# A change to a kernel

A Trainium2 kernel in Tile for eight cores. Each change is traced through the code before it is run; then its result is given, and at the end why.

## The inputs

From the reference program:

~~~python
kernel_name = 'mk_adj_preln_d1_adj_r2_1e0d8c'
_drawn_inputs = setup_float32
def setup_float32(seed: int=0):
    np.random.seed(seed)
    _w = jnp.asarray
    def _rec_inputs():
        import jax
        import jax.numpy as jnp
        _gk = jax.random.key(0)
        x = -0.0005207 + 1.001 * jax.random.normal(jax.random.fold_in(_gk, 1), (3327, 256), jnp.float32)
        _a = jax.random.bernoulli(jax.random.fold_in(_gk, 2), 0.00961827, (3327, 3327))
        _a = jnp.logical_or(_a, jnp.eye(3327, dtype=bool))
        _af = _a.astype(jnp.float32)
        _af = _af * jax.random.uniform(jax.random.fold_in(_gk, 3), (3327, 3327), jnp.float32, 0.05, 1)
        adj = _af
        return (x, adj)
    x, adj = _rec_inputs()
    def _L0_gnn_setup():
        import jax, jax.numpy as jnp
        import numpy as np
        N, D_IN, D_ATTN, STEPS, P_NUC, TAU = (2048, 256, 64, 2, 0.9, 1.0)
        LN_EPS = 1e-05
        def _xavier(key, shape):
            fan_in, fan_out = (shape[-2], shape[-1])
            lim = np.sqrt(6.0 / (fan_in + fan_out))
            return jax.random.uniform(key, shape, jnp.float32, -lim, lim)
        def _adj_from_feats(Xa, W1, W2, W3):
            Q = Xa @ W1
            K = Xa @ W3
            logits = Q @ W2 @ K.T / TAU
            idx = jnp.argsort(-logits, axis=1)
            vals = jnp.take_along_axis(logits, idx, axis=1)
            csum = jnp.cumsum(jax.nn.softmax(vals, axis=1), axis=1)
            k_i = jnp.sum(csum < P_NUC, axis=1) + 1
            ranks = jnp.arange(logits.shape[1])[None, :]
            keep_sorted = ranks < k_i[:, None]
            inv = jnp.argsort(idx, axis=1)
            keep = jnp.take_along_axis(keep_sorted, inv, axis=1)
            masked = jnp.where(keep, logits, -jnp.inf)
            return jax.nn.softmax(masked, axis=1)
        key = jax.random.key(0)
        ks = jax.random.split(key, 9)
        return {'X': jax.random.normal(ks[0], (N, D_IN), jnp.float32), 'S': jax.random.uniform(ks[1], (N, N), jnp.float32), 'W1': _xavier(ks[2], (D_IN, D_ATTN)), 'W2': _xavier(ks[3], (D_ATTN, D_ATTN)), 'W3': _xavier(ks[4], (D_IN, D_ATTN)), 'U1': _xavier(ks[5], (STEPS, D_IN, D_IN)), 'U2': _xavier(ks[6], (STEPS, D_IN, D_IN)), 'U3': _xavier(ks[7], (STEPS, D_IN, D_IN)), 'gamma': jnp.ones((D_IN,), jnp.float32), 'beta': jnp.zeros((D_IN,), jnp.float32)}
    _L0_gnn_all = _L0_gnn_setup()
    _L0_gnn_in = {k: v for k, v in _L0_gnn_all.items() if k in ('W1', 'W2', 'W3', 'U1', 'U2', 'U3', 'gamma', 'beta')}
    del _L0_gnn_all
    return {'x': x, 'adj': adj, 'L0_gnn_W1': _L0_gnn_in['W1'], 'L0_gnn_W2': _L0_gnn_in['W2'], 'L0_gnn_W3': _L0_gnn_in['W3'], 'L0_gnn_U1': _L0_gnn_in['U1'], 'L0_gnn_U2': _L0_gnn_in['U2'], 'L0_gnn_U3': _L0_gnn_in['U3'], 'L0_gnn_gamma': _L0_gnn_in['gamma'], 'L0_gnn_beta': _L0_gnn_in['beta']}
def setup_float32(seed=0):
    import zlib
    import numpy as np
    out = dict(_drawn_inputs(seed))
    spreads = {'L0_gnn_gamma': (1.0, 0.2), 'L0_gnn_beta': (0.0, 0.1)}
    factors = {}
    for name, (base, spread) in spreads.items():
        noise = np.random.default_rng([zlib.crc32(name.encode()), seed]).standard_normal(out[name].shape)
        drawn = base * np.exp(spread * noise) if base else spread * noise
        out[name] = jnp.asarray(drawn.astype(out[name].dtype))
    for name, factor in factors.items():
        out[name] = (out[name] * factor).astype(out[name].dtype)
    return out
def setup_inputs():
    return {k: jnp.asarray(v).astype(jnp.bfloat16) for k, v in setup_float32(0).items()}
~~~

## The kernel

This version passes the check below.

~~~python
import numpy as np
import concourse.bass as bass
from concourse import mybir
from concourse.masks import make_identity
A = mybir.AluOpType
F = mybir.ActivationFunctionType
AX = mybir.AxisListType
BF = mybir.dt.bfloat16
F16 = mybir.dt.float16
F32 = mybir.dt.float32
U32 = mybir.dt.uint32
N = 3327
NP = 3328
OWN = 416
QW = 832
D = 256
DA = 64
EPS = 1e-5
PN = 0.9
ROUNDS = 8
FA = 512
NB = 26
PIECES = ((2, 0, 13), (2, 13, 13), (3, 0, 26))
CH1, CH2 = 5120, 4096
WSCALE = 16384.0
LOGSCALE = 14 * float(np.log(2.0))
GROUPS = [list(range(8))]
QT = [(0, 128), (128, 128), (256, 128), (384, 32)]
def input_shard_spec():
    return {}
def kernel(tc, ins, outs):
    nc = tc.nc
    out = outs[0]
    x, adj = ins["x"], ins["adj"]
    W1, W2, W3 = ins["L0_gnn_W1"], ins["L0_gnn_W2"], ins["L0_gnn_W3"]
    U1, U2, U3 = ins["L0_gnn_U1"], ins["L0_gnn_U2"], ins["L0_gnn_U3"]
    gam, bet = ins["L0_gnn_gamma"], ins["L0_gnn_beta"]
    V, S, G, PE = nc.vector, nc.scalar, nc.gpsimd, nc.tensor
    flag_np = np.ones((8, 32), np.float32)
    flag_np[7, 31] = 0.0
    flags = nc.inline_tensor(flag_np, name="rowflags")
    gm_np = (np.arange(128)[:, None] % 32 == np.arange(128)[None, :] % 32).astype(np.float32)
    gmat = nc.inline_tensor(gm_np, name="gmat")
    pid = nc.sync.partition_id()
    row0 = pid * OWN
    last = nc.s_assert_le(pid * OWN + (OWN - 1) - (pid // 7), N - 1)
    with tc.sbuf_pool(name="c", bufs=1) as cp, \
         tc.sbuf_pool(name="big", bufs=1) as bp, \
         tc.sbuf_pool(name="wt", bufs=2) as wp, \
         tc.sbuf_pool(name="w", bufs=3) as sp, \
         tc.psum_pool(name="psl", bufs=2) as pl, \
         tc.psum_pool(name="pss", bufs=2) as ps, \
         tc.psum_pool(name="psa", bufs=2) as pa:
        one1 = cp.tile([1, 1], F32, name="one1")
        V.memset(one1[:], 1.0)
        warm = cp.tile([1, 1], F32, name="warm")
        S.activation(warm[:], one1[:], F.Exp)
        xo = cp.tile([128, 4, D], BF, name="xo")
        nc.sync.dma_start(out=xo[:, 0:3, :], in_=x[bass.ds(row0, 384), :].rearrange("(t p) f -> p t f", p=128))
        nc.sync.dma_start(out=xo[0:31, 3, :], in_=x[bass.ds(row0 + 384, 31), :])
        nc.sync.dma_start(out=xo[31:32, 3, :], in_=x[bass.ds(last, 1), :])
        w1 = cp.tile([128, 2, DA], BF, name="w1")
        w3 = cp.tile([128, 2, 2, DA], BF, name="w3")
        w2 = cp.tile([DA, 2, DA], BF, name="w2")
        for i in range(2):
            nc.scalar.dma_start(out=w3[:, :, i, :], in_=W3[:, :].rearrange("(k p) f -> p k f", p=128))
        nc.scalar.dma_start(out=w1[:], in_=W1[:, :].rearrange("(k p) f -> p k f", p=128))
        for i in range(2):
            nc.scalar.dma_start(out=w2[:, i, :], in_=W2[:, :])
        So = bp.tile([128, 4, NP], BF, name="So", tag="big1")
        V.memset(So[:, :, N:NP], 0.0)
        for t in range(3):
            nc.sync.dma_start(out=So[:, t, 0:N], in_=adj[bass.ds(row0 + 128 * t, 128), :])
        nc.sync.dma_start(out=So[0:31, 3, 0:N], in_=adj[bass.ds(row0 + 384, 31), :])
        nc.sync.dma_start(out=So[31:32, 3, 0:N], in_=adj[bass.ds(last, 1), :])
        flag = cp.tile([32, 1], F32, name="flag")
        nc.sync.dma_start(out=flag[:], in_=flags[bass.ds(pid, 1), :].rearrange("a p -> p a"))
        gm = cp.tile([128, 128], F32, name="gm")
        nc.sync.dma_start(out=gm[:], in_=gmat[:, :])
        u12 = cp.tile([128, 2, 2, 2, D], BF, name="u12")
        for i, U in enumerate((U1, U2)):
            for s in range(2):
                nc.sync.dma_start(out=u12[:, s, :, i, :], in_=U[s, :, :].rearrange("(k p) f -> p k f", p=128))
        u3 = cp.tile([128, 2, 2, D], BF, name="u3")
        nc.sync.dma_start(out=u3[:], in_=U3[:, :, :].rearrange("s (k p) f -> p s k f", p=128))
        gb = cp.tile([128, 2, D], BF, name="gb")
        nc.sync.dma_start(out=gb[:, 0, :], in_=gam[:].partition_broadcast(128))
        nc.sync.dma_start(out=gb[:, 1, :], in_=bet[:].partition_broadcast(128))
        idb = cp.tile([128, 128], BF, name="idb")
        idf = cp.tile([128, 128], F32, name="idf")
        make_identity(nc, idf[:])
        V.tensor_copy(idb[:], idf[:])
        idh = cp.tile([128, 128], F16, name="idh")
        G.tensor_copy(idh[:], idf[:])
        gmh = cp.tile([128, 128], F16, name="gmh")
        G.tensor_copy(gmh[:], gm[:])
        onesb = cp.tile([128, 1], BF, name="onesb")
        V.memset(onesb[:], 1.0)
        mhalf = cp.tile([128, 4], F32, name="mhalf")
        V.memset(mhalf[:], -0.5)
        snd = cp.tile([128, 4, D], BF, name="snd")
        def ln_stats(src, n):
            st = sp.tile([128, 6], F32, name="lnst")
            mv = sp.tile([128, 2], F32, name="lnmv")
            rs = sp.tile([128, 2], F32, name="lnrs")
            V.bn_stats(st[:n], src)
            V.bn_aggr(mv[:n], st[:n])
            V.tensor_scalar(rs[:n, 0:1], mv[:n, 1:2], EPS, None, A.add)
            G.tensor_tensor(rs[:n, 0:1], rs[:n, 0:1], mhalf[:n, 0:1], A.pow)
            return mv, rs
        mv4 = cp.tile([128, 4, 2], F32, name="mv4")
        V.memset(mv4[:], 1.0)
        rs4 = cp.tile([128, 2, 4], F32, name="rs4")
        for t, (o, n) in enumerate(QT):
            st = sp.tile([128, 6], F32, name="lnst")
            V.bn_stats(st[:n], xo[:n, t, :])
            V.bn_aggr(mv4[:n, t, :], st[:n])
        V.tensor_scalar(rs4[:, 0, :], mv4[:, :, 1], EPS, None, A.add)
        G.tensor_tensor(rs4[:, 0, :], rs4[:, 0, :], mhalf[:], A.pow)
        V.scalar_tensor_tensor(rs4[:, 1, :], mv4[:, :, 0], -1.0, rs4[:, 0, :], A.mult, A.mult)
        for t, (o, n) in enumerate(QT):
            if t % 2 == 0:
                S.activation(snd[:n, t, :], xo[:n, t, :], F.Relu, bias=rs4[:n, 1, t:t + 1], scale=rs4[:n, 0, t:t + 1])
            else:
                V.tensor_scalar(snd[:n, t, :], xo[:n, t, :], rs4[:n, 0, t:t + 1], rs4[:n, 1, t:t + 1], A.mult, A.add)
                V.tensor_scalar(snd[:n, t, :], snd[:n, t, :], 0.0, None, A.max)
        def transpose_feat(src, dst, pool=ps, tag="s"):
            for k in range(2):
                p = pool.tile([128, OWN], BF, name="ptr", tag=tag)
                for t, (o, n) in enumerate(QT):
                    PE.transpose(p[:, o:o + n], src(t, n)[:, 128 * k:128 * (k + 1)], idb[:n, :n])
                V.tensor_copy(dst[:, k, :], p[:])
        hT = cp.tile([128, 2, OWN], BF, name="hT")
        transpose_feat(lambda t, n: snd[:n, t, :], hT)
        def proj_k(src, sfx):
            pk = ps.tile([128, OWN], F32, name="pk", tag="s")
            for k in range(2):
                PE.matmul(pk[:], w3[:, k, :, :].rearrange("p a f -> p (a f)"), src[:, k, :], start=(k == 0), stop=(k == 1))
            kT = cp.tile([128, OWN], BF, name="kT" + sfx)
            V.tensor_copy(kT[:], pk[:])
            return kT
        def proj_q(src, sfx):
            pq = ps.tile([DA, OWN], F32, name="pq", tag="s")
            for k in range(2):
                PE.matmul(pq[:], w1[:, k, :], src[:, k, :], start=(k == 0), stop=(k == 1))
            qT = sp.tile([DA, OWN], BF, name="qT")
            S.activation(qT[:], pq[:], F.Copy)
            pq2 = ps.tile([128, OWN], F32, name="pq2", tag="s")
            PE.matmul(pq2[:], w2[:].rearrange("p a f -> p (a f)"), qT[:], start=True, stop=True)
            q2T = cp.tile([128, OWN], BF, name="q2T" + sfx)
            S.activation(q2T[:], pq2[:], F.Copy)
            return q2T
        def gather_rows(src, w, sfx, shared, sems, cc):
            main, tail = shared
            inc = cc.remote_dma_broadcast_einops(main[:], src[:, 0:3, :], remote_sem=sems[0], repeat="R p t f -> S p R t f")
            cc.remote_dma_broadcast_einops(tail[:], src[0:32, 3, :], remote_sem=sems[1], repeat="R p f -> S p R f")
        def merge_tail(tail, dst):
            for g in range(4):
                eng = nc.sync
                eng.dma_start(out=dst[32 * g:32 * g + 32, :, :], in_=tail[:].rearrange("p (h g) f -> p g h f", g=4)[:, g, :, :])
        def blocks(main, tail):
            for b in range(NB):
                yield b, (main[:, b // 3, b % 3, :] if b < 24 else tail[:, b - 24, :])
        kT = proj_k(hT, "0")
        KT0 = cp.tile([128, 8, OWN], BF, name="KT0", tag="KT")
        HG = bp.tile([128, 8, 3, D], BF, name="HG", tag="HG")
        HGs = bp.tile([32, 8, D], BF, name="HGs", tag="HGs")
        HGt = bp.tile([128, 2, D], BF, name="HGt", tag="HGt")
        with tc.collective(replica_groups=GROUPS, shared_outs=[KT0[:], HG[:], HGs[:]], sems=3) as cc:
            s = cc.sems
            cc.remote_dma_broadcast_einops(KT0[:], kT[:], remote_sem=s[0], repeat="R p f -> S p R f")
            gather_rows(snd, D, "h", (HG, HGs), s[1:], cc)
            cc.wait_inc(s[0], 16, acquire=[KT0[:]])
            cc.wait_inc(s[1], 16, acquire=[HG[:]])
            cc.wait_inc(s[2], 16, acquire=[HGs[:]])
        merge_tail(HGs, HGt)
        q2T0 = proj_q(hT, "0")
        E = bp.tile([128, 3, NP], F16, name="E")
        ED = bp.tile([128, QW], F16, name="ED")
        V.memset(E[:, :, N:NP], 0.0)
        V.memset(ED[96:128, QW - 1:QW], 0.0)
        pend = []
        WAIT = "wait"
        class Side:
            def __init__(self, gen):
                self.gen, self.stop = gen, False
            def run(self, budget):
                while budget > 0 and not self.stop:
                    c = next(self.gen, None)
                    if c is None:
                        return
                    if c == WAIT:
                        self.stop = len(pend) > 0 or self.fresh
                    else:
                        budget -= c
            def flush(self, limit):
                self.fresh = len(pend) > 0
                for _ in range(min(limit, len(pend))):
                    pend.pop(0)()
            def next_round(self):
                self.fresh = False
                self.stop = len(pend) > 0 and self.stop
            def finish(self):
                self.next_round()
                while True:
                    self.flush(99)
                    self.fresh = self.stop = False
                    c = next(self.gen, None)
                    if c is None:
                        break
                self.flush(99)
        def attention(q2T, KTg, sfx, side):
            KTf = KTg[:].rearrange("p r f -> p (r f)")
            def t_(shape, name, dt=F32):
                return cp.tile(shape, dt, name=name + sfx, tag=name)
            nmx, T, cst = t_([128, 4], "nmx"), t_([128, 4], "T"), t_([128, 4], "cst")
            lh, tlo = t_([128, 2, 2, 4], "lh"), t_([128, 4], "tlo")
            curs = [t_([128, 3, 4], "cur0"), t_([128, 3, 4], "cur1")]
            ths = [t_([128, 2, 2, 4], "th0"), t_([128, 2, 2, 4], "th1")]
            f2 = t_([128, 4], "f2")
            yc, m1, m2 = t_([128, 4], "yc"), t_([128, 4], "m1"), t_([128, 4], "m2")
            dC, dG, rc = t_([128, 2, 4], "dC"), t_([128, 2, 4], "dG"), t_([128, 2, 2, 4], "rc")
            ok, nok, ge, okl = (t_([128, 4], nm, U32) for nm in ("ok", "nok", "ge", "okl"))
            pd = t_([128, 2], "pd")
            ja = wp.tile([128, NP], F16, name="ja" + sfx, tag="ja", bufs=1)
            jp = wp.tile([128, 2, QW], F16, name="jp" + sfx, tag="jp", bufs=1)
            jm = wp.tile([128, NP], F16, name="jm" + sfx, tag="W")
            jv = wp.tile([128, NP], F16, name="jv" + sfx, tag="jv", bufs=1)
            t0 = [t_([128, 2], "t0%d" % t) for t in range(4)]
            V.memset(f2[:], 0.0)
            V.memset(yc[:], 0.0)
            def logit(p, o, n, a, b, h, g=0):
                PE.matmul(p, q2T[64 * h:64 * h + 64, o:o + n], KTf[64 * h:64 * h + 64, a:b],
                          start=True, stop=True, tile_position=(64 * h, 32 * g))
            def logits_d():
                p = pl.tile([128, 1024], F32, name="plog", tag="L")
                for g in range(4):
                    for h, (a, b) in enumerate(((0, 512), (512, QW))):
                        logit(p[32 * g:32 * g + 32, a:b], 384, 32, g * QW + a, g * QW + b, h, g)
                return p
            PM = [(c, min(c + 512, N)) for c in range(0, N, 512)]
            PX = [(0, FA), (FA, 1024), (1024, 2048), (2048, 3072), (3072, N)]
            def row_max(t):
                m7 = sp.tile([128, 8], F32, name="m7")
                for i, (a, b) in enumerate(PM):
                    pool, tag = ((ps, "s"), (pa, "a"))[i // 2 % 2]
                    pm = pool.tile([128, 512], F32, name="pmx", tag=tag)
                    logit(pm[:, 0:b - a], QT[t][0], 128, a, b, i % 2)
                    V.tensor_reduce(m7[:, i:i + 1], pm[:, 0:b - a], AX.X, A.max)
                V.tensor_reduce(nmx[:, t:t + 1], m7[:, 0:len(PM)], AX.X, A.max)
                V.tensor_scalar(nmx[:, t:t + 1], nmx[:, t:t + 1], -1.0, LOGSCALE, A.mult, A.add)
            def row_exp(t):
                t4 = sp.tile([128, 5], F32, name="t4")
                for i, (a, b) in enumerate(PX):
                    p = pl.tile([128, 1024], F32, name="plog", tag="L")
                    for h, c in enumerate(range(a, b, 512)):
                        e = min(c + 512, b)
                        logit(p[:, c - a:e - a], QT[t][0], 128, c, e, h)
                    S.activation(E[:, t, a:b], p[:, 0:b - a], F.Exp, bias=nmx[:, t:t + 1], accum_out=t4[:, i:i + 1])
                V.tensor_reduce(T[:, t:t + 1], t4[:], AX.X, A.add)
                if t == 2:
                    V.tensor_reduce(yc[:, 2:3], t4[:, 1:5], AX.X, A.add)
            def first_pivot(t):
                V.tensor_scalar(t0[t][:, 0:1], T[:, t:t + 1], 1.0 / N, None, A.mult)
                V.tensor_scalar(t0[t][:, 1:2], T[:, t:t + 1], -1.0 / N, None, A.mult)
            row_max(0)
            p = logits_d()
            md = sp.tile([128, 1], F32, name="md")
            V.tensor_reduce(md[:], p[:, 0:QW], AX.X, A.max)
            row_max(1)
            pt = ps.tile([1, 128], F32, name="pmt", tag="s")
            PE.matmul(pt[:], md[:], idf[:], start=True, stop=True)
            mr = sp.tile([1, 4, 32], F32, name="mr")
            V.tensor_reduce(mr[:, 0, :], pt[:].rearrange("o (g r) -> o r g", g=4), AX.X, A.max)
            V.tensor_copy(mr[:, 1:4, :], mr[:, 0:1, :].to_broadcast([1, 3, 32]))
            row_exp(0)
            row_max(2)
            pt2 = ps.tile([128, 1], F32, name="pmt2", tag="s")
            PE.matmul(pt2[:], mr[:].rearrange("o g r -> o (g r)"), one1[:], start=True, stop=True)
            V.tensor_scalar(nmx[:, 3:4], pt2[:], -1.0, LOGSCALE, A.mult, A.add)
            first_pivot(0)
            row_exp(1)
            first_pivot(1)
            p = logits_d()
            td = sp.tile([128, 2], F32, name="td")
            V.memset(td[:], 0.0)
            S.activation(ED[:, 0:QW - 1], p[:, 0:QW - 1], F.Exp, bias=nmx[:, 3:4], accum_out=td[:, 0:1])
            S.activation(ED[0:96, QW - 1:QW], p[0:96, QW - 1:QW], F.Exp, bias=nmx[0:96, 3:4], accum_out=td[0:96, 1:2])
            pt = ps.tile([128, 2], F32, name="ptd", tag="s")
            PE.matmul(pt[:], gm[:], td[:], start=True, stop=True)
            V.tensor_reduce(T[:, 3:4], pt[:], AX.X, A.add)
            first_pivot(3)
            row_exp(2)
            first_pivot(2)
            def first_bracket():
                V.tensor_scalar(ths[0][:, 0, 0, :], T[:], 1.0 / N, None, A.mult)
                V.tensor_scalar(ths[0][:, 1, 0, :], T[:], -1.0 / N, None, A.mult)
                V.tensor_scalar(cst[:], T[:], PN, None, A.mult)
                V.tensor_tensor(yc[:], yc[:], cst[:], A.subtract)
                V.tensor_scalar(lh[:, 0, 0, :], T[:], 1.0 - PN, None, A.mult)
                V.memset(lh[:, 0, 1, :], float(N))
                V.memset(tlo[:], 0.0)
                V.tensor_scalar(lh[:, 1, 0, :], T[:], -PN, None, A.mult)
                V.memset(lh[:, 1, 1, :], 0.0)
            def narrow(cur, tp):
                V.copy_predicated(lh[:, 0, :, :], okl[:].unsqueeze(1).to_broadcast([128, 2, 4]), cur[:, 0:2, :])
                V.copy_predicated(tlo[:], okl[:], tp)
            def one_round(r):
                cur, th, nth = curs[r % 2], ths[r % 2], ths[(r + 1) % 2]
                tp, tn = th[:, 0, 0, :], th[:, 1, 0, :]
                C, f = cur[:, 1, :], cur[:, 2, :]
                pv = t0[2][:, 0:1] if r == 0 else tp[:, 2:3]
                tps = [t0[t][:, 0:1] if r == 0 else tp[:, t:t + 1] for t in range(4)]
                tns = [t0[t][:, 1:2] if r == 0 else tn[:, t:t + 1] for t in range(4)]
                pfc = ps.tile([128, 128], F32, name="pfc", tag="s")
                pfd = ps.tile([128, 2, 104], F32, name="pfd", tag="s")
                def fold(dst, ident, m, w, n):
                    for c in range(0, w, n):
                        PE.matmul(dst, ident[:], m[:, c:c + n], start=(c == 0), stop=(c + n == w))
                G.tensor_scalar(jp[:, 0, :], ED[:], tps[3], None, A.is_ge)
                G.tensor_scalar(jp[:, 1, :], ED[:], tps[3], 0.0, A.subtract, A.max)
                def folds():
                    side.next_round()
                    if not r:
                        side.run(CH1)
                    fold(pfc[:], idh, jm[:], NP, 128)
                    fold(pfd[:, 0, :], gmh, jp[:, 0, :], QW, 104)
                    if r:
                        side.run(CH1)
                    fold(pfd[:, 1, :], gmh, jp[:, 1, :], QW, 104)
                def mask_c():
                    V.tensor_scalar(jm[:], E[:, 2, :], tps[2], None, A.is_ge)
                def dve_c():
                    V.tensor_scalar(jv[:, FA:NP], E[:, 2, FA:NP], tps[2], 0.0, A.min, A.add, accum_out=f2[:, 2:3])
                def dve(t):
                    V.tensor_scalar(jv[:], E[:, t, :], tps[t], 0.0, A.is_ge, A.add, accum_out=C[:, t:t + 1])
                for t in range(2):
                    S.activation(ja[:], E[:, t, :], F.Relu, bias=tns[t], accum_out=f[:, t:t + 1])
                S.activation(ja[:, 0:FA], E[:, 2, 0:FA], F.Relu, bias=tns[2], accum_out=f[:, 2:3])
                def pause():
                    side.flush(4 if r == ROUNDS - 2 else 2)
                    side.run(CH2)
                if r:
                    mask_c()
                    folds()
                    pause()
                    narrow(curs[(r + 1) % 2], nth_prev[0])
                    dve(0)
                    V.tensor_tensor(ge[:], tp, tlo[:], A.is_ge)
                    dve(1)
                    dve_c()
                    V.tensor_reduce(C[:, 2:3], pfc[:], AX.X, A.add)
                else:
                    dve(0)
                    dve(1)
                    mask_c()
                    folds()
                    pause()
                    first_bracket()
                    V.tensor_tensor(ge[:], tp, tlo[:], A.is_ge)
                    dve_c()
                    V.tensor_reduce(C[:, 2:3], pfc[:], AX.X, A.add)
                V.tensor_tensor(m2[:], yc[:], f2[:], A.subtract)
                V.tensor_reduce(cur[:, 1:3, 3], pfd[:], AX.X, A.add)
                V.tensor_tensor(m1[:], C, tp, A.mult)
                V.scalar_tensor_tensor(dC[:], lh[:, :, 1, :], 1e-3, C.unsqueeze(1).to_broadcast([128, 2, 4]), A.add, A.subtract)
                V.tensor_tensor(m2[:], m2[:], f, A.add)
                V.reciprocal(rc[:, 0, :, :], dC[:])
                V.tensor_tensor(cur[:, 0, :], m1[:], m2[:], A.add)
                V.tensor_scalar(rc[:, 1, :, :], rc[:, 0, :, :], -1.0, None, A.mult)
                V.tensor_tensor(dG[:], lh[:, :, 0, :], cur[:, 0:1, :].to_broadcast([128, 2, 4]), A.subtract)
                V.tensor_scalar(ok[:], cur[:, 0, :], 0.0, None, A.is_ge)
                V.tensor_tensor(nth[:].rearrange("p s c f -> p s (c f)"), rc[:].rearrange("p s c f -> p s (c f)"),
                                dG[:].rearrange("p c f -> p (c f)").unsqueeze(1).to_broadcast([128, 2, 8]), A.mult)
                V.tensor_scalar(nok[:], cur[:, 0, :], 0.0, None, A.is_lt)
                V.tensor_tensor(okl[:], ok[:], ge[:], A.mult)
                V.copy_predicated(nth[:, :, 0, :], ok[:].unsqueeze(1).to_broadcast([128, 2, 4]), nth[:, :, 1, :])
                V.copy_predicated(lh[:, 1, :, :], nok[:].unsqueeze(1).to_broadcast([128, 2, 4]), cur[:, 0:2, :])
                nth_prev[0] = tp
                return cur, tp, nth
            nth_prev = [None]
            for r in range(ROUNDS - 1):
                order = {mybir.EngineType.PE, mybir.EngineType.Activation}
                if r:
                    order.add(mybir.EngineType.DVE)
                with tc.manual_schedule(engines=order):
                    cur, tp, nth = one_round(r)
            prev = (cur, tp)
            tp, tn = nth[:, 0, 0, :], nth[:, 1, 0, :]
            fts = [t_([128, 4], "ft%d" % t) for t in range(4)]
            oks = [t_([128, 1], "ok%d" % t, U32) for t in range(4)]
            def count(t):
                ft = fts[t]
                tpt, tnt = tp[:, t:t + 1], tn[:, t:t + 1]
                src, w = (E[:, t, :], NP) if t < 3 else (ED[:], QW)
                dst = pd if t == 3 else ft
                S.activation(ja[:, 0:w], src, F.Relu, bias=tnt, accum_out=dst[:, 1:2])
                V.tensor_scalar(jv[:, 0:w], src, tpt, 0.0, A.is_ge, A.add, accum_out=dst[:, 0:1])
                if t == 3:
                    narrow(*prev)
                    V.tensor_tensor(ge[:], tp, tlo[:], A.is_ge)
                    pdr = ps.tile([128, 2], F32, name="pdr", tag="s")
                    PE.matmul(pdr[:], gm[:], pd[:], start=True, stop=True)
                    V.tensor_copy(ft[:, 0:2], pdr[:])
            def fin(t):
                ft, okt = fts[t], oks[t]
                c, f, g = ft[:, 0:1], ft[:, 1:2], ft[:, 2:3]
                tpt, lt, lg = tp[:, t:t + 1], tlo[:, t:t + 1], lh[:, 0, 0, t:t + 1]
                V.scalar_tensor_tensor(g, c, tpt, f, A.mult, A.add)
                V.tensor_tensor(g, g, cst[:, t:t + 1], A.subtract)
                V.scalar_tensor_tensor(okt[:], g, 0.0, ge[:, t:t + 1], A.is_ge, A.mult)
                V.copy_predicated(lg, okt[:], g)
                V.copy_predicated(lt, okt[:], tpt)
                V.tensor_scalar(ft[:, 3:4], lg, cst[:, t:t + 1], 1.0 / WSCALE, A.add, A.mult)
                V.reciprocal(ft[:, 3:4], ft[:, 3:4])
                return lt, ft[:, 3:4], jv
            return count, fin
        def s_cols(v, b):
            if b < 24:
                return [(slice(0, 128), v[:, b // 3, 128 * (b % 3):128 * (b % 3) + 128])]
            return [(slice(32 * g, 32 * g + 32), v[:, 4 * (b - 24) + g, 384:416]) for g in range(4)]
        def weighted(last, sfx, after):
            WT = bp.tile([128, NB, OWN], BF, name="WT" + sfx, tag="big1")
            count, fin = last
            count(3)
            for t in (3, 0, 1, 2):
                o, n = QT[t]
                if t != 2:
                    count((t + 1) % 4)
                tlo, rw, M = fin(t)
                W = wp.tile([128, NP], BF, name="W", tag="W")
                src, w = (E[:, t, :], NP) if t < 3 else (ED[:], QW)
                cuts = (0, 1248, NP) if t == 0 else (0, w)
                for c0, c1 in zip(cuts, cuts[1:]):
                    V.tensor_scalar(M[:, c0:c1], src[:, c0:c1], tlo, rw, A.is_ge, A.mult)
                    V.tensor_tensor(W[:, c0:c1], M[:, c0:c1], src[:, c0:c1], A.mult)
                Wv = W[:, 0:w].rearrange("p (r c) -> p r c", c=OWN)
                if t < 3:
                    for c in range(0, NB, 8):
                        nb = min(8, NB - c)
                        pool, tag = ((ps, "s"), (pa, "a"))[(c // 8) % 2]
                        p = pool.tile([128, 8, 128], BF, name="ptw", tag=tag)
                        for b in range(c, c + nb):
                            for q, cols in s_cols(Wv, b):
                                PE.transpose(p[q, b - c, :], cols, idb[:])
                        if c == 24:
                            V.tensor_copy(WT[:, c:c + nb, o:o + 128], p[:, 0:nb, :])
                        else:
                            S.activation(WT[:, c:c + nb, o:o + 128], p[:, 0:nb, :], F.Copy)
                else:
                    p = ps.tile([128, 8, 128], BF, name="ptw", tag="s")
                    for j in range(6):
                        PE.transpose(p[:, j, :], Wv[:, j // 3, 128 * (j % 3):128 * (j % 3) + 128], idb[:])
                    p2 = pa.tile([128, 2, 32], F32, name="ptwd", tag="a")
                    for r in range(8):
                        q = 32 * (r % 4)
                        PE.matmul(p2[q:q + 32, r // 4, :], Wv[:, r % 2, 384:416],
                                  idb[:, 32 * (r // 2):32 * (r // 2) + 32], start=True, stop=True, tile_position=(0, q))
                    V.tensor_copy(WT[:, 0:24, o:o + 32].rearrange("p (g j) c -> p g j c", g=4),
                                  p[:, 0:6, :].rearrange("p j (g c) -> p g j c", g=4))
                    V.tensor_copy(WT[:, 24:26, o:o + 32], p2[:])
                after(t, WT)
        V.tensor_scalar(So[0:32, 3, :], So[0:32, 3, :], flag[:], None, A.mult)
        Sov = So[:].rearrange("p t (r c) -> p t r c", c=OWN)
        ST = bp.tile([128, NB, OWN], BF, name="ST")
        def s_transpose(p, t, b0, nb, idt):
            n = QT[t][1]
            for b in range(b0, b0 + nb):
                for q, cols in s_cols(Sov[:n, t, :, :], b):
                    PE.transpose(p[q, b - b0, 0:n], cols, idt[:n, :n])
        def s_early(t):
            for i, b0 in enumerate(range(0, NB, 8)):
                nb = min(8, NB - b0)
                p = pa.tile([128, 8, 128], BF, name="pts", tag="a")
                s_transpose(p, t, b0, nb, idb)
                o, n = QT[t]
                if i % 2:
                    S.activation(ST[:, b0:b0 + nb, o:o + n], p[:, 0:nb, :], F.Copy)
                else:
                    V.tensor_copy(ST[:, b0:b0 + nb, o:o + n], p[:, 0:nb, :])
        def evac(dst, src, scale=1.0):
            S.activation(dst, src, F.Identity, scale=scale)
        SXT = cp.tile([128, 2, OWN], BF, name="SXT")
        def s_first():
            for t, b0, nb in PIECES:
                o, n = QT[t]
                if t < 3:
                    p = pl.tile([128, 16, 128], BF, name="pts4", tag="L")
                else:
                    p = pa.tile([128, NB, 32], BF, name="pts3", tag="a")
                for b in range(b0, b0 + nb):
                    for q, cols in s_cols(Sov[:n, t, :, :], b):
                        PE.transpose(p[q, b - b0, 0:n], cols, idb[:n, :n])
                    yield n
                pend.append(lambda t=t, o=o, n=n, b0=b0, nb=nb, p=p: evac(ST[:, b0:b0 + nb, o:o + n], p[:, 0:nb, 0:n]))
            pcs = pa.tile([128, 8, 4], F32, name="pcs", tag="a")
            for r in range(8):
                for t in range(4):
                    cn = QT[t][1]
                    for qt, (o, n) in enumerate(QT):
                        PE.matmul(pcs[:cn, r, t:t + 1], So[:n, qt, r * OWN + QT[t][0]:r * OWN + QT[t][0] + cn], onesb[:n, :],
                                  start=(qt == 0), stop=(qt == 3))
                    yield 300
            cs = cp.tile([128, 8, 4], F32, name="cs")
            V.memset(cs[:], 0.0)
            pend.append(lambda: evac(cs[:, :, 0:3], pcs[:, :, 0:3]))
            pend.append(lambda: evac(cs[0:32, :, 3:4], pcs[0:32, :, 3:4]))
            yield WAIT
            csg = cp.tile([128, 8, 4], F32, name="csg")
            with tc.collective(replica_groups=GROUPS, shared_outs=[csg[:]], sems=1) as cc:
                (s0,) = cc.sems
                cc.remote_dma_broadcast_einops(csg[:], cs[:], remote_sem=s0, rearrange="R p S t -> S p R t")
                cc.wait_inc(s0, 16, acquire=[csg[:]])
            V.memset(rden[:, 0, :], 1.0)
            ps0 = []
            for fk in range(2):
                p = pl.tile([128, OWN], F32, name="psx", tag="L")
                PE.matmul(p[:], idb[:], hT[:, fk, :], start=True, stop=False)
                yield OWN
                for b, rhs in blocks(HG, HGt):
                    PE.matmul(p[:], rhs[:, 128 * fk:128 * fk + 128], ST[:, b, :], start=False, stop=(b == NB - 1))
                    yield OWN
                pend.append(lambda fk=fk, p=p: evac(SXT[:, fk, :], p[:]))
            p = pa.tile([128, 4], F32, name="prs", tag="a")
            for qt, (o, n) in enumerate(QT):
                for b in range(NB):
                    PE.matmul(p[:n, qt:qt + 1], ST[:, b, o:o + n], onesb[:], start=(b == 0), stop=(b == NB - 1))
                    yield 80
            pend.append(lambda: evac(rden[:, 0, 0:3], p[:, 0:3]))
            pend.append(lambda: evac(rden[0:32, 0, 3:4], p[0:32, 3:4]))
            yield WAIT
            G.tensor_tensor(csg[:, 0:4, :], csg[:, 0:4, :], csg[:, 4:8, :], A.add)
            G.tensor_tensor(csg[:, 0:2, :], csg[:, 0:2, :], csg[:, 2:4, :], A.add)
            G.tensor_tensor(rden[:, 1, :], csg[:, 0, :], csg[:, 1, :], A.add)
            rdf = rden[:].rearrange("p a b -> p (a b)")
            G.tensor_scalar(rdf, rdf, 1.0, 1e-12, A.add, A.max)
            G.tensor_tensor(rdf, rdf, mone[:], A.pow)
            for t, (o, n) in enumerate(QT):
                p = (pl if t % 2 else pa).tile([128, 2, D], F32, name="pvv", tag="La"[1 - t % 2])
                for k in range(2):
                    PE.matmul(p[:n], SXT[:, k, o:o + n], u12[:, 1, k, :, :], start=(k == 0), stop=(k == 1))
                    yield 512
                for i in range(2):
                    pend.append(lambda t=t, n=n, i=i, p=p: evac(vv[:n, t, i, :], p[:n, i, :], rden[:n, i, t:t + 1]))
            yield WAIT
            vvf = vv[:].rearrange("p t i f -> p t (i f)")
            with tc.collective(replica_groups=GROUPS, shared_outs=[VG[:], VGs[:]], sems=2) as cc:
                s = cc.sems
                gather_rows(vvf, 2 * D, "v", (VG, VGs), s, cc)
                cc.wait_inc(s[0], 16, acquire=[VG[:]])
                cc.wait_inc(s[1], 16, acquire=[VGs[:]])
            merge_tail(VGs, VGt)
        def add_scaled(qt, n, p, i):
            tmp = sp.tile([128, D], F32, name="tmpv")
            evac(tmp[:n], p[:n, i, :], rden[:n, i, qt:qt + 1])
            G.tensor_tensor(Y[:n, qt, :], tmp[:n], Y[:n, qt, :], A.add)
        def s_second():
            for qt, (o, n) in enumerate(QT):
                p = pa.tile([128, 2, D], F32, name="psv", tag="a")
                PE.matmul(p[:n], idb[:n, :n], vv[:n, qt, :, :], start=True, stop=False)
                yield 512
                for k in range(2):
                    PE.matmul(p[:n], SXT[:, k, o:o + n], u12[:, 0, k, :, :], start=False, stop=False)
                    yield 512
                for b, rhs in blocks(VG, VGt):
                    PE.matmul(p[:n], ST[:, b, o:o + n], rhs, start=False, stop=(b == NB - 1))
                    yield 512
                for i in range(2):
                    pend.append(lambda qt=qt, n=n, p=p, i=i: add_scaled(qt, n, p, i))
                G.tensor_tensor(xb[:n, qt, :], xo[:n, qt, :], gb[:n, 1, :], A.add)
        mone = cp.tile([128, 8], F32, name="mone")
        V.memset(mone[:], -1.0)
        rden = cp.tile([128, 2, 4], F32, name="rden")
        vv = cp.tile([128, 4, 2, D], BF, name="vv")
        VG = bp.tile([128, 8, 3, 2 * D], BF, name="VG", tag="VG")
        VGs = bp.tile([32, 8, 2 * D], BF, name="VGs", tag="VGs")
        VGt = bp.tile([128, 2, 2 * D], BF, name="VGt", tag="VGt")
        Y = cp.tile([128, 4, D], F32, name="Y")
        xb = cp.tile([128, 4, D], F32, name="xb")
        s_early(0)
        s_early(1)
        with tc.high_priority():
            side0 = Side(s_first())
            fin0 = attention(q2T0, KT0, "s0", side0)
        side0.finish()
        with tc.high_priority():
            aT = cp.tile([128, 2, OWN], BF, name="aT")
            def after0(t, WT):
                if t not in (1, 2):
                    return
                c0, c1 = (0, 256) if t == 1 else (256, OWN)
                p = pl.tile([128, 2, 512], F32, name="pat", tag="L")
                for fk in range(2):
                    for b, rhs in blocks(HG, HGt):
                        PE.matmul(p[:, fk, c0:c1], rhs[:, 128 * fk:128 * fk + 128], WT[:, b, c0:c1],
                                  start=(b == 0), stop=(b == NB - 1))
                for fk in range(2):
                    if fk:
                        V.tensor_scalar(aT[:, fk, c0:c1], p[:, fk, c0:c1], 1.0 / WSCALE, None, A.mult)
                    else:
                        S.activation(aT[:, fk, c0:c1], p[:, fk, c0:c1], F.Copy, scale=1.0 / WSCALE)
            weighted(fin0, "s0", after0)
            kT1 = proj_k(aT, "1")
            v3 = cp.tile([128, 4, D], BF, name="v3")
            for t, (o, n) in enumerate(QT):
                p = ps.tile([128, D], F32, name="pv3", tag="s")
                for k in range(2):
                    PE.matmul(p[:n], aT[:, k, o:o + n], u3[:, 1, k, :], start=(k == 0), stop=(k == 1))
                S.activation(v3[:n, t, :], p[:n], F.Copy)
            KT1 = cp.tile([128, 8, OWN], BF, name="KT1", tag="KT")
            V3G = bp.tile([128, 8, 3, D], BF, name="V3G", tag="HG")
            V3Gs = bp.tile([32, 8, D], BF, name="V3Gs", tag="HGs")
            V3Gt = bp.tile([128, 2, D], BF, name="V3Gt", tag="HGt")
            with tc.collective(replica_groups=GROUPS, shared_outs=[KT1[:], V3G[:], V3Gs[:]], sems=3) as cc:
                s = cc.sems
                cc.remote_dma_broadcast_einops(KT1[:], kT1[:], remote_sem=s[0], repeat="R p f -> S p R f")
                gather_rows(v3, D, "v3", (V3G, V3Gs), s[1:], cc)
                cc.wait_inc(s[0], 16, acquire=[KT1[:]])
                cc.wait_inc(s[1], 16, acquire=[V3G[:]])
                cc.wait_inc(s[2], 16, acquire=[V3Gs[:]])
            merge_tail(V3Gs, V3Gt)
            q2T1 = proj_q(aT, "1")
            for qt, (o, n) in enumerate(QT):
                p = ps.tile([128, D], F32, name="pya", tag="s")
                for k in range(2):
                    PE.matmul(p[:n], aT[:, k, o:o + n], u3[:, 0, k, :], start=(k == 0), stop=(k == 1))
                V.tensor_tensor(Y[:n, qt, :], p[:n], snd[:n, qt, :], A.add)
        with tc.high_priority():
            side1 = Side(s_second())
            fin1 = attention(q2T1, KT1, "s1", side1)
        side1.finish()
        fin = cp.tile([128, 4, D], BF, name="fin")
        FG = bp.tile([128, 8, 3, D], BF, name="FG", tag="VG")
        FGs = bp.tile([32, 8, D], BF, name="FGs", tag="VGs")
        def store(rows, n, src):
            nc.sync.dma_start(out=out[0:7 * OWN, :].rearrange("(r c) f -> c r f", c=OWN)[rows:rows + n, :, :], in_=src[:, 0:7, :])
            k = min(n, N - 7 * OWN - rows)
            nc.scalar.dma_start(out=out[7 * OWN + rows:7 * OWN + rows + k, :], in_=src[0:k, 7, :])
        def after1(qt, WT):
            o, n = QT[qt]
            dst = FG[:, :, qt, :] if qt < 3 else FGs[:]
            pm = pl.tile([128, D], F32, name="pxa", tag="L")
            for b, rhs in blocks(V3G, V3Gt):
                PE.matmul(pm[:n], WT[:, b, o:o + n], rhs, start=(b == 0), stop=(b == NB - 1))
            y = sp.tile([128, D], F32, name="yf")
            if qt == 2:
                V.scalar_tensor_tensor(y[:n], pm[:n], 1.0 / WSCALE, Y[:n, qt, :], A.mult, A.add)
                mv, rs = ln_stats(y[:n], n)
                V.scalar_tensor_tensor(y[:n], y[:n], mv[:n, 0:1], gb[:n, 0, :], A.subtract, A.mult)
                V.scalar_tensor_tensor(fin[:n, qt, :], y[:n], rs[:n, 0:1], xb[:n, qt, :], A.mult, A.add)
            else:
                S.activation(y[:n], pm[:n], F.Copy, scale=1.0 / WSCALE)
                G.tensor_tensor(y[:n], y[:n], Y[:n, qt, :], A.add)
                st = sp.tile([128, 6], F32, name="lnst")
                mv = sp.tile([128, 2], F32, name="lnmv")
                rs = sp.tile([128, 2], F32, name="lnrs")
                V.bn_stats(st[:n], y[:n])
                V.bn_aggr(mv[:n], st[:n])
                G.tensor_scalar(rs[:n, 0:1], mv[:n, 1:2], EPS, None, A.add)
                G.tensor_tensor(rs[:n, 0:1], rs[:n, 0:1], mhalf[:n, 0:1], A.pow)
                G.tensor_scalar(y[:n], y[:n], mv[:n, 0:1], rs[:n, 0:1], A.subtract, A.mult)
                G.tensor_tensor(y[:n], y[:n], gb[:n, 0, :], A.mult)
                G.tensor_tensor(fin[:n, qt, :], y[:n], xb[:n, qt, :], A.add)
            with tc.collective(replica_groups=GROUPS, shared_outs=[dst], sems=1) as cc:
                (s0,) = cc.sems
                cc.remote_dma_broadcast_einops(dst, fin[:n, qt, :], remote_sem=s0, repeat="R p f -> S p R f")
                cc.wait_inc(s0, 16, acquire=[dst])
            store(o, n, dst)
        weighted(fin1, "s1", after1)
~~~

## The check

Each version is built for the chip and then run in the instruction-level simulator with its race detector on. The run must end, and the outputs must be finite and agree with the reference within bounds. A version can fail by a data race, a semaphore race, a deadlock, NaN or inf, wrong values, a read of memory that it has not written, or a refusal by the build. The simulator fills memory that was never written with NaN and refuses most reads of bytes that still belong to an earlier tile. Tile gives a tile its slot at its first write; tiles of one tag take their slots in the order in which the code first writes them, while other ready work may be reordered; a deadlock over slots is found when the kernel is built.

## Change 1, to the kernel above

~~~diff
--- before.py
+++ after.py
@@ -240,58 +240,79 @@
                 return p
             PM = [(c, min(c + 512, N)) for c in range(0, N, 512)]
             PX = [(0, FA), (FA, 1024), (1024, 2048), (2048, 3072), (3072, N)]
-            def row_max(t):
-                m7 = sp.tile([128, 8], F32, name="m7")
-                for i, (a, b) in enumerate(PM):
+            def first_pivot(t):
+                V.tensor_scalar(t0[t][:, 0:1], T[:, t:t + 1], 1.0 / N, None, A.mult)
+                V.tensor_scalar(t0[t][:, 1:2], T[:, t:t + 1], -1.0 / N, None, A.mult)
+            def logits_phase():
+                steps = []
+                def at(time, fn, *args):
+                    steps.append((time, len(steps), fn, args))
+                m7s = [sp.tile([128, 8], F32, name="m7") for t in range(3)]
+                t4s = [cp.tile([128, 5], F32, name="t4%d" % t + sfx, tag="t4%d" % t) for t in range(3)]
+                md = sp.tile([128, 1], F32, name="md")
+                mr = sp.tile([1, 4, 32], F32, name="mr")
+                td = sp.tile([128, 2], F32, name="td")
+                def max_piece(t, i):
+                    a, b = PM[i]
                     pool, tag = ((ps, "s"), (pa, "a"))[i // 2 % 2]
                     pm = pool.tile([128, 512], F32, name="pmx", tag=tag)
                     logit(pm[:, 0:b - a], QT[t][0], 128, a, b, i % 2)
-                    V.tensor_reduce(m7[:, i:i + 1], pm[:, 0:b - a], AX.X, A.max)
-                V.tensor_reduce(nmx[:, t:t + 1], m7[:, 0:len(PM)], AX.X, A.max)
-                V.tensor_scalar(nmx[:, t:t + 1], nmx[:, t:t + 1], -1.0, LOGSCALE, A.mult, A.add)
-            def row_exp(t):
-                t4 = sp.tile([128, 5], F32, name="t4")
-                for i, (a, b) in enumerate(PX):
+                    V.tensor_reduce(m7s[t][:, i:i + 1], pm[:, 0:b - a], AX.X, A.max)
+                def max_end(t):
+                    V.tensor_reduce(nmx[:, t:t + 1], m7s[t][:, 0:len(PM)], AX.X, A.max)
+                    V.tensor_scalar(nmx[:, t:t + 1], nmx[:, t:t + 1], -1.0, LOGSCALE, A.mult, A.add)
+                def max_d():
+                    p = logits_d()
+                    V.tensor_reduce(md[:], p[:, 0:QW], AX.X, A.max)
+                def max_d2():
+                    pt = ps.tile([1, 128], F32, name="pmt", tag="s")
+                    PE.matmul(pt[:], md[:], idf[:], start=True, stop=True)
+                    V.tensor_reduce(mr[:, 0, :], pt[:].rearrange("o (g r) -> o r g", g=4), AX.X, A.max)
+                    V.tensor_copy(mr[:, 1:4, :], mr[:, 0:1, :].to_broadcast([1, 3, 32]))
+                def max_d3():
+                    pt2 = ps.tile([128, 1], F32, name="pmt2", tag="s")
+                    PE.matmul(pt2[:], mr[:].rearrange("o g r -> o (g r)"), one1[:], start=True, stop=True)
+                    V.tensor_scalar(nmx[:, 3:4], pt2[:], -1.0, LOGSCALE, A.mult, A.add)
+                def exp_piece(t, i):
+                    a, b = PX[i]
                     p = pl.tile([128, 1024], F32, name="plog", tag="L")
                     for h, c in enumerate(range(a, b, 512)):
-                        e = min(c + 512, b)
-                        logit(p[:, c - a:e - a], QT[t][0], 128, c, e, h)
-                    S.activation(E[:, t, a:b], p[:, 0:b - a], F.Exp, bias=nmx[:, t:t + 1], accum_out=t4[:, i:i + 1])
-                V.tensor_reduce(T[:, t:t + 1], t4[:], AX.X, A.add)
-                if t == 2:
-                    V.tensor_reduce(yc[:, 2:3], t4[:, 1:5], AX.X, A.add)
-            def first_pivot(t):
-                V.tensor_scalar(t0[t][:, 0:1], T[:, t:t + 1], 1.0 / N, None, A.mult)
-                V.tensor_scalar(t0[t][:, 1:2], T[:, t:t + 1], -1.0 / N, None, A.mult)
-            row_max(0)
-            p = logits_d()
-            md = sp.tile([128, 1], F32, name="md")
-            V.tensor_reduce(md[:], p[:, 0:QW], AX.X, A.max)
-            row_max(1)
-            pt = ps.tile([1, 128], F32, name="pmt", tag="s")
-            PE.matmul(pt[:], md[:], idf[:], start=True, stop=True)
-            mr = sp.tile([1, 4, 32], F32, name="mr")
-            V.tensor_reduce(mr[:, 0, :], pt[:].rearrange("o (g r) -> o r g", g=4), AX.X, A.max)
-            V.tensor_copy(mr[:, 1:4, :], mr[:, 0:1, :].to_broadcast([1, 3, 32]))
-            row_exp(0)
-            row_max(2)
-            pt2 = ps.tile([128, 1], F32, name="pmt2", tag="s")
-            PE.matmul(pt2[:], mr[:].rearrange("o g r -> o (g r)"), one1[:], start=True, stop=True)
-            V.tensor_scalar(nmx[:, 3:4], pt2[:], -1.0, LOGSCALE, A.mult, A.add)
-            first_pivot(0)
-            row_exp(1)
-            first_pivot(1)
-            p = logits_d()
-            td = sp.tile([128, 2], F32, name="td")
-            V.memset(td[:], 0.0)
-            S.activation(ED[:, 0:QW - 1], p[:, 0:QW - 1], F.Exp, bias=nmx[:, 3:4], accum_out=td[:, 0:1])
-            S.activation(ED[0:96, QW - 1:QW], p[0:96, QW - 1:QW], F.Exp, bias=nmx[0:96, 3:4], accum_out=td[0:96, 1:2])
-            pt = ps.tile([128, 2], F32, name="ptd", tag="s")
-            PE.matmul(pt[:], gm[:], td[:], start=True, stop=True)
-            V.tensor_reduce(T[:, 3:4], pt[:], AX.X, A.add)
-            first_pivot(3)
-            row_exp(2)
-            first_pivot(2)
+                        q = min(c + 512, b)
+                        logit(p[:, c - a:q - a], QT[t][0], 128, c, q, h)
+                    S.activation(E[:, t, a:b], p[:, 0:b - a], F.Exp, bias=nmx[:, t:t + 1], accum_out=t4s[t][:, i:i + 1])
+                def exp_end(t):
+                    V.tensor_reduce(T[:, t:t + 1], t4s[t][:, 0:len(PX)], AX.X, A.add)
+                    if t == 2:
+                        V.tensor_reduce(yc[:, 2:3], t4s[t][:, 1:len(PX)], AX.X, A.add)
+                    first_pivot(t)
+                def exp_d():
+                    p = logits_d()
+                    S.activation(ED[:, 0:QW - 1], p[:, 0:QW - 1], F.Exp, bias=nmx[:, 3:4], accum_out=td[:, 0:1])
+                    S.activation(ED[0:96, QW - 1:QW], p[0:96, QW - 1:QW], F.Exp, bias=nmx[0:96, 3:4], accum_out=td[0:96, 1:2])
+                def exp_d2():
+                    pt = ps.tile([128, 2], F32, name="ptd", tag="s")
+                    PE.matmul(pt[:], gm[:], td[:], start=True, stop=True)
+                    V.tensor_reduce(T[:, 3:4], pt[:], AX.X, A.add)
+                    first_pivot(3)
+                V.memset(td[:], 0.0)
+                for t, m, x in ((0, 0.0, 4.5), (1, 5.4, 9.9), (2, 9.9, 14.4)):
+                    for i in range(len(PM)):
+                        at(m + 0.6 * i, max_piece, t, i)
+                    at(m + 4.2, max_end, t)
+                    for i, (a, b) in enumerate(PX):
+                        at(x + 1e-3 * a, exp_piece, t, i)
+                    at(x + 3.8, exp_end, t)
+                at(4.4, max_d)
+                at(6.3, max_d2)
+                at(7.5, max_d3)
+                at(8.0, exp_d)
+                at(10.3, exp_d2)
+                at(14.3, dve_0, 0)
+                at(14.35, dve_0, 1)
+                for _, _, fn, args in sorted(steps, key=lambda s: s[:2]):
+                    fn(*args)
+            def dve_0(t):
+                V.tensor_scalar(jv[:], E[:, t, :], t0[t][:, 0:1], 0.0, A.is_ge, A.add, accum_out=curs[0][:, 1, t:t + 1])
             def first_bracket():
                 V.tensor_scalar(ths[0][:, 0, 0, :], T[:], 1.0 / N, None, A.mult)
                 V.tensor_scalar(ths[0][:, 1, 0, :], T[:], -1.0 / N, None, A.mult)
@@ -334,7 +355,7 @@
                     V.tensor_scalar(jv[:, FA:NP], E[:, 2, FA:NP], tps[2], 0.0, A.min, A.add, accum_out=f2[:, 2:3])
                 def dve(t):
                     V.tensor_scalar(jv[:], E[:, t, :], tps[t], 0.0, A.is_ge, A.add, accum_out=C[:, t:t + 1])
-                for t in range(2):
+                for t in range(2 if r else 1):
                     S.activation(ja[:], E[:, t, :], F.Relu, bias=tns[t], accum_out=f[:, t:t + 1])
                 S.activation(ja[:, 0:FA], E[:, 2, 0:FA], F.Relu, bias=tns[2], accum_out=f[:, 2:3])
                 def pause():
@@ -351,15 +372,18 @@
                     dve_c()
                     V.tensor_reduce(C[:, 2:3], pfc[:], AX.X, A.add)
                 else:
-                    dve(0)
-                    dve(1)
                     mask_c()
+                    jb = wp.tile([128, NP], F16, name="jb" + sfx, tag="W")
+                    V.tensor_scalar(jb[:], E[:, 1, :], tps[1], 0.0, A.subtract, A.max)
                     folds()
+                    pfb = pa.tile([128, 128], F32, name="pfb", tag="a")
+                    fold(pfb[:], idh, jb[:], NP, 128)
                     pause()
                     first_bracket()
                     V.tensor_tensor(ge[:], tp, tlo[:], A.is_ge)
                     dve_c()
                     V.tensor_reduce(C[:, 2:3], pfc[:], AX.X, A.add)
+                    V.tensor_reduce(f[:, 1:2], pfb[:], AX.X, A.add)
                 V.tensor_tensor(m2[:], yc[:], f2[:], A.subtract)
                 V.tensor_reduce(cur[:, 1:3, 3], pfd[:], AX.X, A.add)
                 V.tensor_tensor(m1[:], C, tp, A.mult)
@@ -380,10 +404,9 @@
                 return cur, tp, nth
             nth_prev = [None]
             for r in range(ROUNDS - 1):
-                order = {mybir.EngineType.PE, mybir.EngineType.Activation}
-                if r:
-                    order.add(mybir.EngineType.DVE)
-                with tc.manual_schedule(engines=order):
+                with tc.manual_schedule(engines={mybir.EngineType.PE, mybir.EngineType.Activation, mybir.EngineType.DVE}):
+                    if not r:
+                        logits_phase()
                     cur, tp, nth = one_round(r)
             prev = (cur, tp)
             tp, tn = nth[:, 0, 0, :], nth[:, 1, 0, :]
~~~

### Trace

1. Hunks in order.
   - Hunk 1 turns the logits code into `logits_phase()`: steps carrying times, sorted, then called. It touches `m7` (three tiles in `sp`), `t4%d` (now in `cp`, one tag each), `md`, `mr`, `td`, PSUM tags "s", "a" and "L", and E, ED, T, nmx, yc, t0. `dve_0` writes `curs[0][:, 1, t]` through `jv`.
   - Hunk 2: in round 0 the ACT Relu loop covers t=0 only.
   - Hunk 3: round 0 drops `dve(0)` and `dve(1)`. It adds `jb` (`wp`, tag "W", F16, 3328 columns) and `pfb` (`pa`, tag "a", [128,128] F32), and reduces `pfb` into `f[:, 1:2]`.
   - Hunk 4: DVE is in program order in every round, and `logits_phase()` runs inside round 0's manual block.

2. Sorted order, t=0: max pieces at 0.0 to 3.6, `max_end` at 4.2, `max_d` at 4.4. Exp pieces start at 4.5 with a = 0, 512, 1024, 2048, 3072, so the last is at 7.572, and `exp_end` is at 8.3. `nmx[:, 0:1]` is written at 4.2 and first read at 4.5.
   For t=1: max pieces 5.4 to 9.0, end 9.6, exp 9.9 to 12.972, end 13.7. For t=2: pieces 9.9 to 13.5, end 14.1, exp 14.4 to 17.472, end 18.2.
   The D quarter: `max_d` 4.4, `max_d2` 6.3, `max_d3` 7.5, `exp_d` 8.0, `exp_d2` 10.3. Each reader follows its writer, and the `td` memset precedes all steps.

3. `dve_0` runs at 14.3 and 14.35. It reads `t0[0]` and `t0[1]`, which `first_pivot` writes inside `exp_end` at 8.3 and 13.7. Its target `curs[0][:, 1, t]` is round 0's `C[:, t:t + 1]`, since `curs[r % 2]` with r = 0 is `curs[0]`. The removed counts therefore have a writer before `m1` reads `C`.

4. Can the interleaved PSUM tiles in `logits_phase` block? Pieces 0,1 take "s", 2,3 take "a", 4,5 take "s", 6 takes "a". Each piece issues its matmul and then its own DVE reduce. At 6.3 `pmt` takes "s" after `max_piece(1, 1)` at 6.0, so the slot holder's reader is already traced and precedes it on DVE. "L" tiles in `exp_piece`, `max_d` and `exp_d` likewise have their reader right behind the matmul. Every wait points backwards in program order.

5. `m7s` makes three `sp` tiles of one tag with `bufs=3`, first written in the order t=0,1,2. `t4s` has separate tags and columns 0 to 4, all five written before `t4s[t][:, 0:len(PX)]` is read. No uninitialised column is read.

6. `jb`: E − pivot, then max with 0, on F16 SBUF operands with an fp32 [128,1] scalar. The pad columns of E are 0 from `V.memset(E[:, :, N:NP], 0.0)`; minus a positive pivot and clamped they contribute 0. 3328/128 = 26 fold matmuls with an identity, then a column sum, give the same quantity as Relu's accumulator. Tag "W" has `bufs=2`: `jm` and `jb` occupy both. No third "W" tile is written before the rounds end, so that tag suffices. Value and shape are sound.

7. `pfb` is in `pa`, tag "a", `bufs=2`. Which other "a" tiles live when it is first written? In round 0 `folds()` comes just before, and it runs `if not r:` / `side.run(CH1)` with CH1 = 5120. By hand for `s_first`:
   - (2,0,13): 13 yields of 128, 1664; tile `pts4`, tag "L"; one evac appended to `pend`.
   - (2,13,13): another 1664, total 3328; second `pts4`, tag "L"; second evac.
   - (3,0,26): 26 yields of 32, 832, total 4160; tile `pts3`, `pa` tag "a"; third evac.
   - `pcs`, `pa` tag "a": yields of 300. Budget left 960, then 660, 360, 60, −240. Four of eight r values are written, and the generator stops there.
   So both "a" slots hold `pts3` and `pcs` when `fold(pfb[:], ...)` is issued.

8. When is either released? A tile is released after all its accessors. The only reader of `pts3` is the third entry of `pend`. After `pfb`'s fold comes `pause()`, with `side.flush(4 if r == ROUNDS - 2 else 2)`; r = 0 gives 2. The first two pops are the `pts4` evacs, so `pts3`'s evac stays queued. It reaches ACT only at round 1's `pause()`. The evac of `pcs` is later still, as its remaining four r steps are issued after `pfb` on PE.

9. Can round 1's evac run without `pfb`? Round 1's ACT stream starts with `S.activation(ja[:], E[:, t, :], F.Relu, bias=tns[t], ...)`, where `tns` comes from `nth` of round 0. That `nth` is `rc` times `dG`; `dG` reads `cur[:, 0:1, :]`, which is `m1 + m2`, and `m2` adds `f`. `f[:, 1:2]` is now written by `V.tensor_reduce(f[:, 1:2], pfb[:], AX.X, A.add)`. ACT is in program order inside the block, so the evac cannot pass those Relus.

10. The cycle: `pfb`'s first matmul needs an "a" slot; the slot needs `pts3`'s evac; the evac sits behind round 1's Relus; the Relus need `nth`; `nth` needs `f[:, 1:2]`; that needs `pfb`. Could `pfb` be first written before `pts3` or `pcs`? Tiles of one tag are first written in code order, and PE is itself in manual order, so no. Before this change the third "a" tile was `prs`, written only after `yield WAIT` had let the queue drain.

11. The second attention has only one-tile demands at that point: `s_second` takes one `psv` per qt. Its budget of 5120 reaches about ten 512-cost yields, inside qt = 0, so one "a" slot stays free for `pfb` there. The stall belongs to the first attention, with `side0`.

12. DVE being ordered in round 0 adds no separate fault: `first_bracket` writes `ths[0]` and `tlo` after `pause()` and before `ge` reads them. `m1` reads `tp` from `ths[0]` afterwards.

13. Weighing: the arithmetic of the new `f[:, 1:2]` and the step ordering hold. The third "a" tile is the fault, and it is certain on every schedule, since PE and ACT are both in program order there. The slot allocation should find no way forward when the kernel is built, so the expected result is a deadlock over slots, met before any value is computed.

Verdict before the run: it deadlocks (chance of passing: 4 in 100).

### Result

The version deadlocked.

~~~text
concourse.bass_interp.DeadlockException: Deadlock detected!
Tile f2s1_1913 (needed by I-1933, InstMemset from kernel.py::230) is waiting for a slot of tag 'f2' of pool 'c' (bufs=1); all of that tag's slots are held by f2s0_362.
Tile ycs1_1914 (needed by I-1934, InstMemset from kernel.py::231) is waiting for a slot of tag 'yc' of pool 'c' (bufs=1); all of that tag's slots are held by ycs0_363.
Tile pfb_696 (needed by I-697, InstMatmult from kernel.py::340) is waiting for a slot of tag 'a' of pool 'psa' (bufs=2); all of that tag's slots are held by pcs_637, pts3_604.
If the tiles on a line above must be live at the same time, raise bufs= for their tag or give some of them another tag.
Core 0, ins I-698, InstMatmult from kernel.py::340 deadlocked waiting for instruction I-697, InstMatmult from kernel.py::340 to start in instruction I-698
Core 0, ins I-699, InstMatmult from kernel.py::340 deadlocked waiting for instruction I-698, InstMatmult from kernel.py::340 to start in instruction I-699
Core 0, ins I-707, InstMatmult from kernel.py::340 deadlocked waiting for instruction I-706, InstMatmult from kernels/tile_own_f
~~~

## Trying a fix

Steps 7 to 10 found this: `pfb_696`, needed by I-697, is their third "a" tile behind `pcs_637` and `pts3_604`. The `f2s1` and `ycs1` lines only wait downstream. `pfb` needs room outside tag "a"; the bank of `pfc` has it. The message is cut after I-699.

~~~diff
--- before.py
+++ after.py
@@ -334,5 +334,5 @@
                 tps = [t0[t][:, 0:1] if r == 0 else tp[:, t:t + 1] for t in range(4)]
                 tns = [t0[t][:, 1:2] if r == 0 else tn[:, t:t + 1] for t in range(4)]
-                pfc = ps.tile([128, 128], F32, name="pfc", tag="s")
+                pfc = ps.tile([128, 2, 128], F32, name="pfc", tag="s")
                 pfd = ps.tile([128, 2, 104], F32, name="pfd", tag="s")
                 def fold(dst, ident, m, w, n):
@@ -345,5 +345,5 @@
                     if not r:
                         side.run(CH1)
-                    fold(pfc[:], idh, jm[:], NP, 128)
+                    fold(pfc[:, 0, :], idh, jm[:], NP, 128)
                     fold(pfd[:, 0, :], gmh, jp[:, 0, :], QW, 104)
                     if r:
@@ -371,5 +371,5 @@
                     dve(1)
                     dve_c()
-                    V.tensor_reduce(C[:, 2:3], pfc[:], AX.X, A.add)
+                    V.tensor_reduce(C[:, 2:3], pfc[:, 0, :], AX.X, A.add)
                 else:
                     mask_c()
@@ -377,12 +377,11 @@
                     V.tensor_scalar(jb[:], E[:, 1, :], tps[1], 0.0, A.subtract, A.max)
                     folds()
-                    pfb = pa.tile([128, 128], F32, name="pfb", tag="a")
-                    fold(pfb[:], idh, jb[:], NP, 128)
+                    fold(pfc[:, 1, :], idh, jb[:], NP, 128)
                     pause()
                     first_bracket()
                     V.tensor_tensor(ge[:], tp, tlo[:], A.is_ge)
                     dve_c()
-                    V.tensor_reduce(C[:, 2:3], pfc[:], AX.X, A.add)
-                    V.tensor_reduce(f[:, 1:2], pfb[:], AX.X, A.add)
+                    V.tensor_reduce(C[:, 2:3], pfc[:, 0, :], AX.X, A.add)
+                    V.tensor_reduce(f[:, 1:2], pfc[:, 1, :], AX.X, A.add)
                 V.tensor_tensor(m2[:], yc[:], f2[:], A.subtract)
                 V.tensor_reduce(cur[:, 1:3, 3], pfd[:], AX.X, A.add)
~~~

No third "a" tile is left, so nothing in round 0 waits for the evac of `pts3`. `pfc` grows to 1024 bytes per partition, inside its 2 KiB bank, so the PSUM total stays. The new fold's `start` comes after the `jm` fold has stopped; it clears bits and keeps the finished sums. Both reads follow both folds. The remaining risk is a second fault in the reordered logits phase or in DVE's fixed order, which the deadlock may have hidden. Chance of passing: 87 in 100.

The patched version passed the check.

The patched version passed in the simulator and was not run on a chip. The patch cures the fault: round 0 keeps the fold of `jb` without a third "a" tile. What it gives up is the separate bank, so by Tile's bank tracking the read of `pfc[:, 0, :]` waits for the fold of `jb` too. Moving that fold behind a `pause()` that flushes three entries reads as another cure, but no run tested it. The message is cut inside the line of I-707, not after I-699 as the try says.

## Why change 1 failed

The rule comes from the code and the message: a tile needs a free slot of its tag at its first write, and PE and Activation keep program order inside `manual_schedule`. Before the change, round 0 took no "a" tile of its own beside the side generator's two. The next one, `prs`, came after `yield WAIT`, when the queued evacuations had drained.

The shared bank is sound too. By the Trainium skill's PSUM page, a new group's first matmul clears bits and not data, and the first fold is complete by then, so its sums remain.

On a chip. The build stops while the instructions are being ordered, so no program exists and nothing reaches a chip.

The trace in hindsight. Steps 7 to 10 decided it. The recount agrees on 3328 after both `pts4` pieces and 4160 after `pts3`, then 660, 360, 60 and −240, so four of the 32 `pcs` steps are issued.

Two counts in the trace are false. `yield 300` stands inside the loop over `t`, so the four yields of step 7 are the four `t` of r = 0: one of eight r values is written, not four. For the same reason step 8's remainder is seven r values, or 28 yields, not four r steps. The slot holders and the cycle are unchanged, because `pcs` is unfinished either way. The "same quantity" of step 6 holds only up to rounding: `jb` rounds each term to F16 before the fold adds it, while the accumulator of the Relu adds fp32 results.

Step 11 recounts: ten yields of 512 spend 5120 inside qt = 0, with one "a" slot in use. The patched version keeps the logits order, `jb` and the early counts and passes, which settles the doubts closed in steps 2 to 6 and 12 for the simulator, though no run tested those hunks one by one.

To carry over. When work on engines kept in program order takes a new tile, count which tiles of that tag are still held at its first write, those of a side generator included. Then check whether the last use that would free a slot is issued behind work that needs the new tile.
